# A change to a kernel

A Trainium2 kernel in Tile. Each change is traced through the code before it is run; then its result is given, and at the end why.

## The inputs

From the reference program:

~~~python
kernel_name = 'mk_sandwich_d1_jaxref_r4_4ece8e'
~~~

The reference program's inputs, by name, type and shape:

~~~text
L0_attn_x: float32 [16, 512, 256]
L0_attn_in_proj_w: float32 [1288, 256]
L0_attn_conv_w: float32 [768, 4]
L0_attn_conv_b: float32 [768]
L0_attn_dt_bias: float32 [8]
L0_attn_A_log: float32 [8]
L0_attn_D: float32 [8]
L0_attn_norm_w: float32 [512]
L0_attn_out_proj_w: float32 [256, 512]
L0_ffn_W1: float32 [1024, 256]
L0_ffn_b1: float32 [1024]
L0_ffn_W2: float32 [256, 1024]
L0_ffn_b2: float32 [256]
~~~

## The kernel

This version passes the check below.

~~~python
from contextlib import ExitStack
import concourse.bass as bass
import concourse.tile as tile
from concourse import mybir
from concourse.masks import make_identity
from concourse._compat import with_exitstack
F32 = mybir.dt.float32
AF = mybir.ActivationFunctionType
ALU = mybir.AluOpType
AX = mybir.AxisListType
PSUM = bass.MemoryType.PSUM
P = 128
L = 512
NC = L // P
DM = 256
DI = 512
NST = 128
NH = 8
HD = 64
CONV = DI + 2 * NST
NCV = CONV // P
DPROJ = 2 * DI + 2 * NST + NH
FF = 1024
NF = FF // P
EPS = 1e-5
ATANH = [1.0 / k for k in (17, 15, 13, 11, 9, 7, 5, 3)]
@with_exitstack
def mamba_ffn_kernel(
    ctx: ExitStack,
    tc: tile.TileContext,
    x: bass.AP,
    w_in: bass.AP,
    conv_w: bass.AP,
    conv_b: bass.AP,
    dt_bias: bass.AP,
    a_log: bass.AP,
    d_skip: bass.AP,
    norm_w: bass.AP,
    w_out: bass.AP,
    w1: bass.AP,
    b1: bass.AP,
    w2: bass.AP,
    b2: bass.AP,
    out: bass.AP,
):
    nc = tc.nc
    NB = x.shape[0]
    const = ctx.enter_context(tc.tile_pool(name="const", bufs=1))
    io = ctx.enter_context(tc.tile_pool(name="io", bufs=4))
    sa = ctx.enter_context(tc.tile_pool(name="sa", bufs=2))
    three = ctx.enter_context(tc.tile_pool(name="three", bufs=3))
    one = ctx.enter_context(tc.tile_pool(name="one", bufs=1))
    big = ctx.enter_context(tc.tile_pool(name="big", bufs=4))
    sb = ctx.enter_context(tc.tile_pool(name="sb", bufs=2))
    small = ctx.enter_context(tc.tile_pool(name="small", bufs=3))
    ps_a = ctx.enter_context(tc.tile_pool(name="ps_a", bufs=2, space=PSUM))
    ps_tr = ctx.enter_context(tc.tile_pool(name="ps_tr", bufs=2, space=PSUM))
    ps_y = ctx.enter_context(tc.tile_pool(name="ps_y", bufs=2, space=PSUM))
    ps_c = ctx.enter_context(tc.tile_pool(name="ps_c", bufs=2, space=PSUM))
    xin = {}
    def load_x(b):
        xt = io.tile([P, NC, DM], F32, tag="xin", name=f"xin_{b}")
        nc.sync.dma_start(xt, x[b].rearrange("(c p) d -> p c d", p=P))
        xin[b] = xt
    load_x(0)
    ident = const.tile([P, P], F32)
    make_identity(nc, ident)
    ones = const.tile([P, P], F32)
    nc.gpsimd.memset(ones, 1.0)
    incl = const.tile([P, P], F32)
    nc.gpsimd.affine_select(
        out=incl, in_=ones, compare_op=ALU.is_ge, fill=0.0, base=0,
        pattern=[[1, P]], channel_multiplier=-1,
    )
    after = const.tile([P, P], F32)
    nc.gpsimd.affine_select(
        out=after, in_=ones, compare_op=ALU.is_gt, fill=0.0, base=0,
        pattern=[[-1, P]], channel_multiplier=1,
    )
    mhalf = const.tile([P, NC], F32)
    nc.gpsimd.memset(mhalf, -0.5)
    win_sb = const.tile([P, 2, DPROJ], F32)
    win_v = w_in.rearrange("(k p) n -> p k n", p=P)
    nc.sync.dma_start(win_sb[:, :, DI : DI + CONV], win_v[:, :, DI : DI + CONV])
    cw_sb = const.tile([P, NCV, 4], F32)
    nc.scalar.dma_start(cw_sb, conv_w)
    cb_sb = const.tile([P, NCV], F32)
    nc.scalar.dma_start(cb_sb, conv_b)
    nc.sync.dma_start(win_sb[:, :, 0:DI], win_v[:, :, 0:DI])
    nc.sync.dma_start(win_sb[:, :, DI + CONV :], win_v[:, :, DI + CONV :])
    dtb = const.tile([P, NH], F32)
    nc.scalar.dma_start(dtb, dt_bias.partition_broadcast(P))
    alog = const.tile([P, NH], F32)
    nc.scalar.dma_start(alog, a_log.partition_broadcast(P))
    dsk = const.tile([P, NH], F32)
    nc.scalar.dma_start(dsk, d_skip.partition_broadcast(P))
    nw_sb = const.tile([P, DI // P], F32)
    nc.scalar.dma_start(nw_sb, norm_w)
    b1_sb = const.tile([P, NF], F32)
    nc.scalar.dma_start(b1_sb, b1)
    b2_sb = const.tile([P, DM], F32)
    nc.scalar.dma_start(b2_sb, b2.partition_broadcast(P))
    wo_sb = const.tile([P, DI // P, DM], F32)
    nc.sync.dma_start(wo_sb, w_out.rearrange("(k p) n -> p k n", p=P))
    w1_sb = const.tile([P, 2, FF], F32)
    nc.sync.dma_start(w1_sb, w1.rearrange("(k p) n -> p k n", p=P))
    w2_sb = const.tile([P, NF, DM], F32)
    nc.sync.dma_start(w2_sb, w2.rearrange("(k p) n -> p k n", p=P))
    negA = const.tile([P, NH], F32)
    nc.scalar.activation(negA, alog, AF.Exp)
    nc.vector.tensor_scalar_mul(negA, negA, -1.0)
    def fold_norm():
        for k in range(DI // P):
            nc.vector.tensor_scalar_mul(wo_sb[:, k, :], wo_sb[:, k, :], nw_sb[:, k : k + 1])
    def ternary(w, n):
        part = small.tile([P, 1], F32, tag="tpart", name=f"tpart_{n}")
        nc.vector.tensor_reduce(part, w, AX.XY, ALU.add, apply_absolute_value=True)
        tot = ps_tr.tile([P, 512], F32, tag="tr", name=f"ttot_{n}")
        nc.tensor.matmul(tot[:, 0:1], ones, part, start=True, stop=True)
        half = small.tile([P, 1], F32, tag="thalf", name=f"thalf_{n}")
        nc.vector.tensor_scalar(half, tot[:, 0:1], 1.0 / (DM * FF), 1e-8, ALU.mult, ALU.max)
        nc.vector.tensor_scalar_mul(half, half, 0.5)
        nhalf = small.tile([P, 1], F32, tag="tnhalf", name=f"tnhalf_{n}")
        nc.vector.tensor_scalar_mul(nhalf, half, -1.0)
        flat = w.rearrange("p k n -> p (k n)")
        for q in range(2):
            wq = flat[:, q * 1024 : (q + 1) * 1024]
            low = one.tile([P, 1024], F32, tag="r", name=f"tlow_{n}_{q}")
            nc.vector.tensor_scalar(low, wq, nhalf, None, ALU.is_lt)
            nc.vector.scalar_tensor_tensor(low, wq, half, low, ALU.is_gt, ALU.subtract)
            nc.vector.tensor_sub(low, low, wq)
            nc.vector.tensor_add(wq, wq, low)
    def row_stats(src, name):
        st = small.tile([P, NC, 6], F32, tag="st", name=f"st_{name}")
        mv = small.tile([P, NC, 2], F32, tag="mv", name=f"mv_{name}")
        for c in range(NC):
            nc.vector.bn_stats(st[:, c, :], src[:, c, :])
            nc.vector.bn_aggr(mv[:, c, :], st[:, c, :])
        rs = small.tile([P, NC], F32, tag="rs", name=f"rs_{name}")
        nc.vector.tensor_scalar_add(rs, mv[:, :, 1], EPS)
        nc.gpsimd.tensor_tensor(rs, rs, mhalf, ALU.pow)
        return mv, rs
    def normalized(dst, src, name):
        mv, rs = row_stats(src, name)
        for c in range(NC):
            nc.vector.tensor_scalar(
                dst[:, c, :], src[:, c, :], mv[:, c, 0:1], rs[:, c : c + 1],
                ALU.subtract, ALU.mult,
            )
    def transposed(dst, src, name):
        for k in range(2):
            pt = ps_tr.tile([P, 512], F32, tag="tr", name=f"pt_{name}_{k}")
            for c in range(NC):
                nc.tensor.transpose(
                    pt[:, c * P : (c + 1) * P], src[:, c, k * P : (k + 1) * P], ident
                )
            nc.scalar.copy(dst[:, k, :], pt)
    def heads(t):
        return t.rearrange("p (h d) -> p h d", h=NH)
    def stage_a(b):
        if b + 1 < NB:
            load_x(b + 1)
        x1 = three.tile([P, NC, DM], F32, tag="x1", name=f"x1_{b}")
        normalized(x1, xin[b], f"a{b}")
        x1T = one.tile([P, 2, L], F32, tag="x1T", name=f"x1T_{b}")
        transposed(x1T, x1, f"a{b}")
        yield 0.9
        pdt = ps_tr.tile([P, 512], F32, tag="tr", name=f"pdt_{b}")
        for c in range(NC):
            for k in range(2):
                nc.tensor.matmul(
                    pdt[:, c * NH : (c + 1) * NH],
                    x1T[:, k, c * P : (c + 1) * P],
                    win_sb[:, k, DI + CONV :],
                    start=(k == 0), stop=(k == 1),
                )
        dt = sa.tile([P, NC, NH], F32, tag="dt", name=f"dt_{b}")
        nc.vector.tensor_tensor(
            dt, pdt[:, 0 : NC * NH].rearrange("p (c h) -> p c h", c=NC),
            dtb.unsqueeze(1).to_broadcast([P, NC, NH]), ALU.add,
        )
        yield 1.7
        xbc = sa.tile([P, NCV, L], F32, tag="xbc", name=f"xbc_{b}")
        zs = three.tile([P, NC, DI], F32, tag="zs", name=f"zs_{b}")
        seqs[b] = dict(x1=x1, dt=dt, xbc=xbc, zs=zs)
        for m in range(NCV):
            pm = ps_a.tile([P, L], F32, tag="a", name=f"pm_{b}_{m}")
            for k in range(2):
                nc.tensor.matmul(
                    pm, win_sb[:, k, DI + m * P : DI + (m + 1) * P], x1T[:, k, :],
                    start=(k == 0), stop=(k == 1),
                )
            cv = sb.tile([P, L], F32, tag="cv", name=f"cv_{b}_{m}", bufs=3)
            nc.scalar.activation(cv, pm, AF.Copy, scale=cw_sb[:, m, 3:4])
            for j in range(1, 4):
                nc.vector.scalar_tensor_tensor(
                    cv[:, j:], pm[:, 0 : L - j], cw_sb[:, m, 3 - j : 4 - j], cv[:, j:],
                    ALU.mult, ALU.add,
                )
            yield 1.7
            if m < NC:
                pz = ps_a.tile([P, L], F32, tag="a", name=f"pz_{b}_{m}")
                for k in range(2):
                    nc.tensor.matmul(
                        pz, x1T[:, k, m * P : (m + 1) * P], win_sb[:, k, 0:DI],
                        start=(k == 0), stop=(k == 1),
                    )
                nc.scalar.activation(zs[:, m, :], pz, AF.Silu)
            nc.scalar.activation(xbc[:, m, :], cv, AF.Silu, bias=cb_sb[:, m : m + 1])
            if m < NC:
                yield 1.7
    def stage_b1(b):
        dt = seqs[b]["dt"]
        e = small.tile([P, NC, NH], F32, tag="sp_e", name=f"sp_e_{b}")
        nc.vector.scalar_tensor_tensor(e, dt, -1.0, dt, ALU.mult, ALU.max)
        nc.scalar.activation(e, e, AF.Exp, scale=-1.0)
        z = small.tile([P, NC, NH], F32, tag="sp_z", name=f"sp_z_{b}")
        nc.vector.tensor_scalar_add(z, e, 2.0)
        nc.vector.reciprocal(z, z)
        nc.vector.tensor_mul(z, z, e)
        nc.vector.tensor_mul(e, z, z)
        acc = small.tile([P, NC, NH], F32, tag="sp_a", name=f"sp_a_{b}")
        nc.vector.tensor_scalar_mul(acc, e, ATANH[0])
        for k in ATANH[1:]:
            nc.vector.scalar_tensor_tensor(acc, acc, k, e, ALU.add, ALU.mult)
        nc.vector.scalar_tensor_tensor(acc, acc, 1.0, z, ALU.add, ALU.mult)
        nc.vector.tensor_scalar_max(dt, dt, 0.0)
        nc.vector.scalar_tensor_tensor(dt, acc, 2.0, dt, ALU.mult, ALU.add)
        a = small.tile([P, NC, NH], F32, tag="a", name=f"a_{b}")
        nc.vector.tensor_tensor(a, dt, negA.unsqueeze(1).to_broadcast([P, NC, NH]), ALU.mult)
        pd = ps_tr.tile([P, 512], F32, tag="tr", name=f"pd_{b}")
        W = NC * NH
        af = a.rearrange("p c h -> p (c h)")
        for i, tri in enumerate((incl, after, ones)):
            nc.tensor.matmul(pd[:, i * W : (i + 1) * W], tri, af, start=True, stop=True)
        dec = small.tile([P, 3, NC, NH], F32, tag="dec", name=f"dec_{b}")
        nc.scalar.activation(dec.rearrange("p i c h -> p (i c h)"), pd[:, 0 : 3 * W], AF.Exp)
        yield 0.5
        mts = []
        for c in range(NC):
            n = f"{b}_{c}"
            r = one.tile([P, NH, P], F32, tag="r", name=f"r_{n}")
            nc.gpsimd.tensor_tensor(
                r, incl.unsqueeze(1).to_broadcast([P, NH, P]),
                a[:, c, :].unsqueeze(2).to_broadcast([P, NH, P]), ALU.mult,
            )
            mt = big.tile([P, NH, P], F32, tag="mt", name=f"mt_{n}")
            for q in range(2):
                hs = slice(4 * q, 4 * q + 4)
                pe = ps_a.tile([P, 512], F32, tag="a", name=f"pe_{n}_{q}")
                nc.tensor.matmul(
                    pe, after, r[:, hs, :].rearrange("p h t -> p (h t)"), start=True, stop=True
                )
                nc.scalar.activation(mt[:, hs, :].rearrange("p h t -> p (h t)"), pe, AF.Exp)
                yield 0.85
            mts.append(mt)
        seqs[b].update(dec=dec, mts=mts)
    def stage_b2(b):
        s = seqs[b]
        dt, xbc, zs, dec, mts = s["dt"], s["xbc"], s["zs"], s["dec"], s["mts"]
        def over_d(t):
            return t.unsqueeze(2).to_broadcast([P, NH, HD])
        ss = small.tile([P, NC], F32, tag="ss", name=f"ss_{b}")
        def prepare(c):
            n = f"{b}_{c}"
            tok = slice(c * P, (c + 1) * P)
            px = ps_tr.tile([P, 512], F32, tag="tr", name=f"px_{n}")
            for m in range(4):
                nc.tensor.transpose(px[:, m * P : (m + 1) * P], xbc[:, m, tok], ident)
            xdt = sb.tile([P, DI], F32, tag="xdt", name=f"xdt_{n}")
            nc.vector.tensor_tensor(heads(xdt), heads(px), over_d(dt[:, c, :]), ALU.mult)
            xd = sb.tile([P, DI], F32, tag="xd", name=f"xd_{n}")
            nc.vector.tensor_tensor(heads(xd), heads(px), over_d(dsk), ALU.mult)
            pg = ps_tr.tile([P, 512], F32, tag="tr", name=f"pg_{n}")
            nc.tensor.matmul(pg[:, 0:P], xbc[:, 4, tok], xbc[:, 5, tok], start=True, stop=True)
            nc.tensor.transpose(pg[:, P : 2 * P], xbc[:, 4, tok], ident)
            cbt = sb.tile([P, P], F32, tag="cbt", name=f"cbt_{n}")
            nc.vector.tensor_tensor(cbt, pg[:, 0:P], incl, ALU.mult)
            bT = xend = None
            if c < NC - 1:
                bT = sb.tile([P, P], F32, tag="bT", name=f"bT_{n}")
                nc.vector.tensor_copy(bT, pg[:, P : 2 * P])
                xend = sb.tile([P, DI], F32, tag="xend", name=f"xend_{n}")
                nc.gpsimd.tensor_tensor(
                    heads(xend), heads(xdt), over_d(dec[:, 1, c, :]), ALU.mult
                )
            nc.vector.tensor_tensor(
                mts[c], mts[c], cbt.unsqueeze(1).to_broadcast([P, NH, P]), ALU.mult
            )
            return xdt, xd, bT, xend
        state = None
        ready = prepare(0)
        yield 0.8
        for c in range(NC):
            n = f"{b}_{c}"
            tok = slice(c * P, (c + 1) * P)
            xdt, xd, bT, xend = ready
            if c < NC - 1:
                pst = ps_y.tile([P, DI], F32, tag="y", name=f"pst_{n}")
                nc.tensor.matmul(pst, bT, xend, start=True, stop=True)
                nstate = sb.tile([P, DI], F32, tag="state", name=f"state_{n}")
                if c == 0:
                    nc.vector.tensor_copy(nstate, pst)
                else:
                    nc.gpsimd.tensor_tensor(
                        heads(nstate), heads(state), over_d(dec[:, 2, c, :]), ALU.mult
                    )
                    nc.vector.tensor_tensor(nstate, pst, nstate, ALU.add)
                yield 0.9
                ready = prepare(c + 1)
                yield 0.8
            py = ps_y.tile([P, DI], F32, tag="y", name=f"py_{n}")
            for h in range(NH):
                nc.tensor.matmul(
                    py[:, h * HD : (h + 1) * HD], mts[c][:, h, :], xdt[:, h * HD : (h + 1) * HD],
                    start=True, stop=True,
                )
            y = sb.tile([P, DI], F32, tag="yt", name=f"y_{n}")
            nc.vector.tensor_tensor(y, py, xd, ALU.add)
            yield 1.7
            if c > 0:
                pi = ps_y.tile([P, DI], F32, tag="y", name=f"pi_{n}")
                nc.tensor.matmul(pi, xbc[:, 5, tok], state, start=True, stop=True)
                yi = one.tile([P, DI], F32, tag="yi", name=f"yi_{n}")
                nc.vector.tensor_tensor(heads(yi), heads(pi), over_d(dec[:, 0, c, :]), ALU.mult)
                nc.vector.tensor_tensor(y, y, yi, ALU.add)
            nc.gpsimd.tensor_tensor(zs[:, c, :], y, zs[:, c, :], ALU.mult)
            sq = one.tile([P, DI], F32, tag="sq", name=f"sq_{n}")
            nc.scalar.activation(sq, zs[:, c, :], AF.Square, accum_out=ss[:, c : c + 1])
            if c < NC - 1:
                state = nstate
            if c > 0:
                yield 0.9
        rms = small.tile([P, NC], F32, tag="rms", name=f"rms_{b}")
        nc.vector.tensor_scalar(rms, ss, 1.0 / DI, EPS, ALU.mult, ALU.add)
        nc.gpsimd.tensor_tensor(rms, rms, mhalf, ALU.pow)
        s["rms"] = rms
    def stage_c1(b):
        s = seqs[b]
        g, rms, x1 = s["zs"], s["rms"], s["x1"]
        att = one.tile([P, NC, DM], F32, tag="att", name=f"att_{b}")
        for c in range(NC):
            pt = ps_tr.tile([P, 512], F32, tag="tr", name=f"pgt_{b}_{c}")
            for k in range(4):
                nc.tensor.transpose(
                    pt[:, k * P : (k + 1) * P], g[:, c, k * P : (k + 1) * P], ident
                )
            gT = sb.tile([P, 4, P], F32, tag="gT", name=f"gT_{b}_{c}")
            nc.scalar.copy(gT.rearrange("p k t -> p (k t)"), pt)
            yield 0.5
            po = ps_c.tile([P, L], F32, tag="c", name=f"po_{b}_{c}")
            for k in range(4):
                nc.tensor.matmul(
                    po[:, 0:DM], gT[:, k, :], wo_sb[:, k, :], start=(k == 0), stop=(k == 3)
                )
            nc.vector.scalar_tensor_tensor(
                att[:, c, :], po[:, 0:DM], rms[:, c : c + 1], x1[:, c, :], ALU.mult, ALU.add
            )
            yield 1.7
        x2 = one.tile([P, NC, DM], F32, tag="x2", name=f"x2_{b}")
        normalized(x2, att, f"c{b}")
        nc.vector.tensor_tensor(x2, x2, xin[b], ALU.add)
        yield 3.0
        x3 = one.tile([P, NC, DM], F32, tag="att", name=f"x3_{b}")
        normalized(x3, x2, f"f{b}")
        yield 3.0
        x3T = one.tile([P, 2, L], F32, tag="x3T", name=f"x3T_{b}")
        transposed(x3T, x3, f"f{b}")
        s.update(x2=x2, x3T=x3T)
        yield 0.9
    def stage_c2(b):
        s = seqs.pop(b)
        x2, x3T = s["x2"], s["x3T"]
        hT = one.tile([P, NF, L], F32, tag="hT", name=f"hT_{b}")
        for f in range(NF):
            ph = ps_c.tile([P, L], F32, tag="c", name=f"ph_{b}_{f}")
            for k in range(2):
                nc.tensor.matmul(
                    ph, w1_sb[:, k, f * P : (f + 1) * P], x3T[:, k, :],
                    start=(k == 0), stop=(k == 1),
                )
            nc.scalar.activation(hT[:, f, :], ph, AF.Gelu, bias=b1_sb[:, f : f + 1])
            yield 1.7
        o = one.tile([P, NC, DM], F32, tag="o", name=f"o_{b}")
        for c in range(NC):
            pf = ps_c.tile([P, L], F32, tag="c", name=f"pf_{b}_{c}")
            for f in range(NF):
                nc.tensor.matmul(
                    pf[:, 0:DM], hT[:, f, c * P : (c + 1) * P], w2_sb[:, f, :],
                    start=(f == 0), stop=(f == NF - 1),
                )
                if f == NF // 2 - 1:
                    yield 1.7
            nc.vector.tensor_tensor(o[:, c, :], pf[:, 0:DM], b2_sb, ALU.add)
            yield 1.7
        normalized(o, o, f"o{b}")
        nc.gpsimd.tensor_tensor(o, o, x2, ALU.add)
        nc.sync.dma_start(out[b].rearrange("(c p) d -> p c d", p=P), o)
        yield 0.1
    def chain(*stages):
        for st in stages:
            yield from st
    def interleave(*streams):
        live = [[g, w, lo, hi, 0.0] for g, w, lo, hi in streams]
        while live:
            at = [lo + (hi - lo) * done / w for _, w, lo, hi, done in live]
            i = at.index(min(at))
            step = next(live[i][0], None)
            if step is None:
                live.pop(i)
            else:
                live[i][4] += step
    seqs = {}
    A_WORK, B1_WORK, B2_WORK, C1_WORK, C2_WORK = 19.6, 7.3, 15.5, 15.7, 27.3
    with tc.manual_schedule(engines={mybir.EngineType.Activation}):
        interleave((stage_a(0), A_WORK, 0.0, 1.0))
        fold_norm()
        ternary(w1_sb, 1)
        ternary(w2_sb, 2)
        for i in range(NB + 1):
            first, second = [], []
            head = []
            work = 0.0
            if i < NB:
                head.append(stage_b1(i))
                work += B1_WORK
            if i + 1 < NB:
                head.append(stage_a(i + 1))
                work += A_WORK
            if head:
                first.append((chain(*head), work, 0.0, 1.0))
            if i > 0:
                first.append((stage_c1(i - 1), C1_WORK, 0.0, 0.7))
                second.append((stage_c2(i - 1), C2_WORK, 0.0, 1.0))
            if i < NB:
                second.append((stage_b2(i), B2_WORK, 0.0, 0.9))
            interleave(*first)
            interleave(*second)
def kernel(
    L0_attn_x, L0_attn_in_proj_w, L0_attn_conv_w, L0_attn_conv_b, L0_attn_dt_bias, L0_attn_A_log,
    L0_attn_D, L0_attn_norm_w, L0_attn_out_proj_w, L0_ffn_W1, L0_ffn_b1, L0_ffn_W2, L0_ffn_b2,
):
    import numpy as np
    import concourse.bacc as bacc
    from concourse.bass_utils import run_bass_kernel_spmd
    def columns(v):
        return np.asarray(v).reshape(-1, P).T
    laid_out = {
        "x": L0_attn_x,
        "w_in": np.asarray(L0_attn_in_proj_w).T,
        "conv_w": np.asarray(L0_attn_conv_w).reshape(NCV, P, 4).transpose(1, 0, 2),
        "conv_b": columns(L0_attn_conv_b),
        "dt_bias": L0_attn_dt_bias,
        "a_log": L0_attn_A_log,
        "d_skip": L0_attn_D,
        "norm_w": columns(L0_attn_norm_w),
        "w_out": np.asarray(L0_attn_out_proj_w).T,
        "w1": np.asarray(L0_ffn_W1).T,
        "b1": columns(L0_ffn_b1),
        "w2": np.asarray(L0_ffn_W2).T,
        "b2": L0_ffn_b2,
    }
    nc = bacc.Bacc("TRN2", target_bir_lowering=False, num_devices=1)
    arrays, args = {}, []
    for name, v in laid_out.items():
        v = np.ascontiguousarray(v)
        arrays[f"in_{name}"] = v
        args.append(
            nc.dram_tensor(f"in_{name}", v.shape, mybir.dt.from_np(v.dtype), kind="ExternalInput").ap()
        )
    shape = arrays["in_x"].shape
    args.append(nc.dram_tensor("out_0", shape, F32, kind="ExternalOutput").ap())
    with tile.TileContext(nc) as tc:
        mamba_ffn_kernel(tc, *args)
    r = run_bass_kernel_spmd(nc, [arrays], core_ids=[0])
    return r.results[0]["out_0"]
~~~

## The check

Each version is built for the chip and then run in the instruction-level simulator with its race detector on. The run must end, and the outputs must be finite and agree with the reference within bounds. A version can fail by a data race, a semaphore race, a deadlock, NaN or inf, wrong values, a read of memory that it has not written, or a refusal by the build. The simulator fills memory that was never written with NaN and refuses most reads of bytes that still belong to an earlier tile. Tile gives a tile its slot at its first write; tiles of one tag take their slots in the order in which the code first writes them, while other ready work may be reordered; a deadlock over slots is found when the kernel is built.

## Change 1, to the kernel above

~~~diff
--- before.py
+++ after.py
@@ -5,6 +5,7 @@
 from concourse.masks import make_identity
 from concourse._compat import with_exitstack
 F32 = mybir.dt.float32
+BF16 = mybir.dt.bfloat16
 AF = mybir.ActivationFunctionType
 ALU = mybir.AluOpType
 AX = mybir.AxisListType
@@ -46,13 +47,14 @@
     nc = tc.nc
     NB = x.shape[0]
     const = ctx.enter_context(tc.tile_pool(name="const", bufs=1))
-    io = ctx.enter_context(tc.tile_pool(name="io", bufs=4))
+    io = ctx.enter_context(tc.tile_pool(name="io", bufs=3))
     sa = ctx.enter_context(tc.tile_pool(name="sa", bufs=2))
     three = ctx.enter_context(tc.tile_pool(name="three", bufs=3))
     one = ctx.enter_context(tc.tile_pool(name="one", bufs=1))
     big = ctx.enter_context(tc.tile_pool(name="big", bufs=4))
     sb = ctx.enter_context(tc.tile_pool(name="sb", bufs=2))
     small = ctx.enter_context(tc.tile_pool(name="small", bufs=3))
+    dram = ctx.enter_context(tc.tile_pool(name="dram", bufs=2, space=bass.MemoryType.DRAM))
     ps_a = ctx.enter_context(tc.tile_pool(name="ps_a", bufs=2, space=PSUM))
     ps_tr = ctx.enter_context(tc.tile_pool(name="ps_tr", bufs=2, space=PSUM))
     ps_y = ctx.enter_context(tc.tile_pool(name="ps_y", bufs=2, space=PSUM))
@@ -62,7 +64,8 @@
         xt = io.tile([P, NC, DM], F32, tag="xin", name=f"xin_{b}")
         nc.sync.dma_start(xt, x[b].rearrange("(c p) d -> p c d", p=P))
         xin[b] = xt
-    load_x(0)
+    for b in range(min(3, NB)):
+        load_x(b)
     ident = const.tile([P, P], F32)
     make_identity(nc, ident)
     ones = const.tile([P, P], F32)
@@ -77,6 +80,19 @@
         out=after, in_=ones, compare_op=ALU.is_gt, fill=0.0, base=0,
         pattern=[[-1, P]], channel_multiplier=1,
     )
+    euler = const.tile([P, NC * NH], F32)
+    nc.gpsimd.memset(euler, 2.718281828459045)
+    rhs_e = const.tile([P, NC, NH, P], BF16)
+    nc.vector.memset(rhs_e.rearrange("p c h t -> p (c h t)"), 0.0)
+    for j in range(3):
+        for c in range(NC):
+            nc.gpsimd.affine_select(
+                out=rhs_e[:, c], in_=rhs_e[:, c], compare_op=ALU.not_equal, fill=-1.0, base=-j,
+                pattern=[[-3, NH], [0, P]], channel_multiplier=1,
+            )
+    lhs_e = const.tile([P, NC, P], BF16)
+    nc.vector.memset(lhs_e, 0.0)
+    nc.vector.memset(lhs_e[0:27], 1.0)
     mhalf = const.tile([P, NC], F32)
     nc.gpsimd.memset(mhalf, -0.5)
     win_sb = const.tile([P, 2, DPROJ], F32)
@@ -123,9 +139,10 @@
         nhalf = small.tile([P, 1], F32, tag="tnhalf", name=f"tnhalf_{n}")
         nc.vector.tensor_scalar_mul(nhalf, half, -1.0)
         flat = w.rearrange("p k n -> p (k n)")
+        work = one.tile([P, NF, L], F32, tag="hT", name=f"tlow_{n}")
         for q in range(2):
             wq = flat[:, q * 1024 : (q + 1) * 1024]
-            low = one.tile([P, 1024], F32, tag="r", name=f"tlow_{n}_{q}")
+            low = work[:, 2 * q : 2 * q + 2, :].rearrange("p f t -> p (f t)")
             nc.vector.tensor_scalar(low, wq, nhalf, None, ALU.is_lt)
             nc.vector.scalar_tensor_tensor(low, wq, half, low, ALU.is_gt, ALU.subtract)
             nc.vector.tensor_sub(low, low, wq)
@@ -158,8 +175,6 @@
     def heads(t):
         return t.rearrange("p (h d) -> p h d", h=NH)
     def stage_a(b):
-        if b + 1 < NB:
-            load_x(b + 1)
         x1 = three.tile([P, NC, DM], F32, tag="x1", name=f"x1_{b}")
         normalized(x1, xin[b], f"a{b}")
         x1T = one.tile([P, 2, L], F32, tag="x1T", name=f"x1T_{b}")
@@ -180,10 +195,31 @@
             dtb.unsqueeze(1).to_broadcast([P, NC, NH]), ALU.add,
         )
         yield 1.7
+        W = NC * NH
+        df = dt.rearrange("p c h -> p (c h)")
+        e = small.tile([P, W], F32, tag="sp_e", name=f"sp_e_{b}")
+        nc.vector.scalar_tensor_tensor(e, df, -1.0, df, ALU.mult, ALU.min)
+        nc.gpsimd.tensor_tensor(e, euler, e, ALU.pow)
+        z = small.tile([P, W], F32, tag="sp_z", name=f"sp_z_{b}")
+        nc.vector.tensor_scalar_add(z, e, 2.0)
+        nc.vector.reciprocal(z, z)
+        nc.vector.tensor_mul(z, z, e)
+        nc.vector.tensor_mul(e, z, z)
+        acc = small.tile([P, W], F32, tag="sp_a", name=f"sp_a_{b}")
+        nc.vector.tensor_scalar_mul(acc, e, ATANH[0])
+        for k in ATANH[1:]:
+            nc.vector.scalar_tensor_tensor(acc, acc, k, e, ALU.add, ALU.mult)
+        nc.vector.scalar_tensor_tensor(acc, acc, 1.0, z, ALU.add, ALU.mult)
+        nc.vector.tensor_scalar_max(df, df, 0.0)
+        nc.vector.scalar_tensor_tensor(df, acc, 2.0, df, ALU.mult, ALU.add)
+        a = small.tile([P, NC, NH], F32, tag="a", name=f"a_{b}")
+        nc.vector.tensor_tensor(a, dt, negA.unsqueeze(1).to_broadcast([P, NC, NH]), ALU.mult)
         xbc = sa.tile([P, NCV, L], F32, tag="xbc", name=f"xbc_{b}")
         zs = three.tile([P, NC, DI], F32, tag="zs", name=f"zs_{b}")
         seqs[b] = dict(x1=x1, dt=dt, xbc=xbc, zs=zs)
         for m in range(NCV):
+            if m == 4:
+                sums_of(b, a)
             pm = ps_a.tile([P, L], F32, tag="a", name=f"pm_{b}_{m}")
             for k in range(2):
                 nc.tensor.matmul(
@@ -209,52 +245,54 @@
             nc.scalar.activation(xbc[:, m, :], cv, AF.Silu, bias=cb_sb[:, m : m + 1])
             if m < NC:
                 yield 1.7
-    def stage_b1(b):
-        dt = seqs[b]["dt"]
-        e = small.tile([P, NC, NH], F32, tag="sp_e", name=f"sp_e_{b}")
-        nc.vector.scalar_tensor_tensor(e, dt, -1.0, dt, ALU.mult, ALU.max)
-        nc.scalar.activation(e, e, AF.Exp, scale=-1.0)
-        z = small.tile([P, NC, NH], F32, tag="sp_z", name=f"sp_z_{b}")
-        nc.vector.tensor_scalar_add(z, e, 2.0)
-        nc.vector.reciprocal(z, z)
-        nc.vector.tensor_mul(z, z, e)
-        nc.vector.tensor_mul(e, z, z)
-        acc = small.tile([P, NC, NH], F32, tag="sp_a", name=f"sp_a_{b}")
-        nc.vector.tensor_scalar_mul(acc, e, ATANH[0])
-        for k in ATANH[1:]:
-            nc.vector.scalar_tensor_tensor(acc, acc, k, e, ALU.add, ALU.mult)
-        nc.vector.scalar_tensor_tensor(acc, acc, 1.0, z, ALU.add, ALU.mult)
-        nc.vector.tensor_scalar_max(dt, dt, 0.0)
-        nc.vector.scalar_tensor_tensor(dt, acc, 2.0, dt, ALU.mult, ALU.add)
-        a = small.tile([P, NC, NH], F32, tag="a", name=f"a_{b}")
-        nc.vector.tensor_tensor(a, dt, negA.unsqueeze(1).to_broadcast([P, NC, NH]), ALU.mult)
-        pd = ps_tr.tile([P, 512], F32, tag="tr", name=f"pd_{b}")
+    def sums_of(b, a):
         W = NC * NH
         af = a.rearrange("p c h -> p (c h)")
+        pd = ps_tr.tile([P, 512], F32, tag="tr", name=f"pd_{b}")
         for i, tri in enumerate((incl, after, ones)):
             nc.tensor.matmul(pd[:, i * W : (i + 1) * W], tri, af, start=True, stop=True)
+        nc.tensor.matmul(pd[0:W, 3 * W : 3 * W + P], af, incl, start=True, stop=True)
+        sums = small.tile([P, 3, W], F32, tag="sums", name=f"sums_{b}")
+        nc.vector.tensor_copy(sums.rearrange("p i w -> p (i w)"), pd[:, 0 : 3 * W])
+        cum = pd[0:W, 3 * W : 3 * W + P]
+        cp = small.tile([W, 3, P], BF16, tag="cp", name=f"cp_{b}", bufs=1)
+        rest = small.tile([W, P], F32, tag="cr", name=f"cr_{b}", bufs=1)
+        nc.vector.tensor_copy(cp[:, 0, :], cum)
+        nc.vector.tensor_sub(rest, cum, cp[:, 0, :])
+        nc.vector.tensor_copy(cp[:, 1, :], rest)
+        nc.vector.tensor_sub(cp[:, 2, :], rest, cp[:, 1, :])
+        away = dram.tile([NC, NH, 3, P], BF16, tag="away", name=f"away_{b}")
+        nc.sync.dma_start(away.rearrange("c h j t -> (c h) j t"), cp)
+        nc.sync.dma_start(
+            lhs_e[0:24], away.rearrange("c h j t -> (h j) c t")
+        )
+        nc.sync.dma_start(
+            rhs_e[24:27].rearrange("j c h t -> j (c h) t"),
+            away.rearrange("c h j t -> j (c h) t"),
+        )
+        seqs[b]["sums"] = sums
+    def stage_b1(b):
+        s = seqs[b]
         dec = small.tile([P, 3, NC, NH], F32, tag="dec", name=f"dec_{b}")
-        nc.scalar.activation(dec.rearrange("p i c h -> p (i c h)"), pd[:, 0 : 3 * W], AF.Exp)
-        yield 0.5
+        nc.scalar.activation(
+            dec.rearrange("p i c h -> p (i c h)"), s["sums"].rearrange("p i w -> p (i w)"), AF.Exp
+        )
         mts = []
         for c in range(NC):
             n = f"{b}_{c}"
-            r = one.tile([P, NH, P], F32, tag="r", name=f"r_{n}")
-            nc.gpsimd.tensor_tensor(
-                r, incl.unsqueeze(1).to_broadcast([P, NH, P]),
-                a[:, c, :].unsqueeze(2).to_broadcast([P, NH, P]), ALU.mult,
-            )
             mt = big.tile([P, NH, P], F32, tag="mt", name=f"mt_{n}")
             for q in range(2):
                 hs = slice(4 * q, 4 * q + 4)
                 pe = ps_a.tile([P, 512], F32, tag="a", name=f"pe_{n}_{q}")
                 nc.tensor.matmul(
-                    pe, after, r[:, hs, :].rearrange("p h t -> p (h t)"), start=True, stop=True
+                    pe, lhs_e[:, c, :],
+                    rhs_e[:, c, hs, :].rearrange("p h t -> p (h t)"),
+                    start=True, stop=True,
                 )
                 nc.scalar.activation(mt[:, hs, :].rearrange("p h t -> p (h t)"), pe, AF.Exp)
-                yield 0.85
+                yield 0.25
             mts.append(mt)
-        seqs[b].update(dec=dec, mts=mts)
+        s.update(dec=dec, mts=mts)
     def stage_b2(b):
         s = seqs[b]
         dt, xbc, zs, dec, mts = s["dt"], s["xbc"], s["zs"], s["dec"], s["mts"]
@@ -284,8 +322,8 @@
                 nc.gpsimd.tensor_tensor(
                     heads(xend), heads(xdt), over_d(dec[:, 1, c, :]), ALU.mult
                 )
-            nc.vector.tensor_tensor(
-                mts[c], mts[c], cbt.unsqueeze(1).to_broadcast([P, NH, P]), ALU.mult
+            nc.vector.scalar_tensor_tensor(
+                mts[c], mts[c], 1.0, cbt.unsqueeze(1).to_broadcast([P, NH, P]), ALU.min, ALU.mult
             )
             return xdt, xd, bT, xend
         state = None
@@ -325,8 +363,7 @@
                 nc.vector.tensor_tensor(heads(yi), heads(pi), over_d(dec[:, 0, c, :]), ALU.mult)
                 nc.vector.tensor_tensor(y, y, yi, ALU.add)
             nc.gpsimd.tensor_tensor(zs[:, c, :], y, zs[:, c, :], ALU.mult)
-            sq = one.tile([P, DI], F32, tag="sq", name=f"sq_{n}")
-            nc.scalar.activation(sq, zs[:, c, :], AF.Square, accum_out=ss[:, c : c + 1])
+            nc.scalar.activation(y, zs[:, c, :], AF.Square, accum_out=ss[:, c : c + 1])
             if c < NC - 1:
                 state = nstate
             if c > 0:
@@ -360,6 +397,8 @@
         x2 = one.tile([P, NC, DM], F32, tag="x2", name=f"x2_{b}")
         normalized(x2, att, f"c{b}")
         nc.vector.tensor_tensor(x2, x2, xin[b], ALU.add)
+        if b + 3 < NB:
+            load_x(b + 3)
         yield 3.0
         x3 = one.tile([P, NC, DM], F32, tag="att", name=f"x3_{b}")
         normalized(x3, x2, f"f{b}")
@@ -411,7 +450,7 @@
             else:
                 live[i][4] += step
     seqs = {}
-    A_WORK, B1_WORK, B2_WORK, C1_WORK, C2_WORK = 19.6, 7.3, 15.5, 15.7, 27.3
+    A_WORK, B1_WORK, B2_WORK, C1_WORK, C2_WORK = 19.6, 2.0, 15.5, 15.7, 27.3
     with tc.manual_schedule(engines={mybir.EngineType.Activation}):
         interleave((stage_a(0), A_WORK, 0.0, 1.0))
         fold_norm()
~~~

### Trace

1. The diff, in order.
 - `BF16` name. `io` goes from 4 to 3 bufs. A DRAM pool `dram` with 2 bufs. `load_x` runs for up to three batches at the start.
 - Constants `euler` [128,32] F32, `rhs_e` [128,4,8,128] BF16 and `lhs_e` [128,4,128] BF16.
 - `ternary` scratch moves from tag `r` to tag `hT`.
 - `stage_a` loses `load_x(b + 1)` and gains the softplus, `a`, and `sums_of` at `m == 4`.
 - `sums_of`: one more matmul into `pd`, tiles `sums`, `cp`, `cr`, `away`, and three DMAs.
 - `stage_b1`: `r` is gone, `pe` comes from `lhs_e` and `rhs_e`.
 - `stage_b2`: a min with 1.0, and Square writes into `y`; tag `sq` is gone.
 - `stage_c1` loads batch `b + 3`. `B1_WORK` changes.

2. Input loads. Slots: xin_0, xin_1 and xin_2 take the three. `load_x(b + 3)` follows `nc.vector.tensor_tensor(x2, x2, xin[b], ALU.add)`, the last read of xin_b, so the slot's last reader precedes the new writer in the code. Is xin_3 present for `stage_a(3)`? That stage runs at i=2; `stage_c1(0)` ran at i=1. In general stage_a(i+1) needs the load from stage_c1(i-2), made at i-1. Present each trip; with NB below 3 the `min` holds.

3. Selector rows. `affine_select` evaluates p - j - 3h and fills -1.0 where it is zero. j=0 gives p=0,3,..,21; j=2 gives p=2,..,23. Rows 24 to 127 would need h=8 and stay zero. So `rhs_e[3h+j, c, h, :]` is -1 over every c. `lhs_e` is zero, then rows 0 to 26 are 1. Every byte is written before the matmul reads all 128 rows, so no NaN times zero arises. The memsets start at partition 0, and the copies that start at partition 24 are DMAs.

4. The cumulative sum. `nc.tensor.matmul(pd[0:W, 3 * W : 3 * W + P], af, incl, ...)` has lhsT [128,32] and rhs [128,128]; the output is 32 partitions, columns 96 to 223 of one bank. It holds sum over k<=t of a[k,w], w = c*8+h. Its start flag clears written bits of the first quadrant only; the three earlier products were single-matmul groups, complete, and the Trainium skill's PSUM page says bits are cleared, not data. The values survive.

5. The split. `cp[:,0]` is bf16 of cum, `rest` the remainder, then the next two pieces. Three bf16 pieces carry about 24 bits. Each vector operation takes only one PSUM input. Outputs are SBUF, so the 4-byte PSUM write rule does not apply.

6. The DRAM trip. `away` [4,8,3,128] viewed `(c h) j t` matches `cp` [32,3,128]. For `lhs_e[0:24]`, h has stride 384 and j 128, so (h j) merges at 128 with 24 entries, c stride 3072. Row 3h+j therefore holds piece j of head h, the same row as the selector. For rows 24 to 26, j has stride 128 and (c h) stride 384, shape [3,32,128] on both sides. The dtypes agree, so no cast falls on a sync DMA. Could the two loads pass the store, since the skill's DMA page says a queue does not order them? All accesses are to a pool tile, whose read-after-write Tile tracks with semaphores. Ordered.

7. The result of the matmul. pe[s,h,t] = -cum[h,s] + cum[h,t], the sum of a over s<k<=t, what `after` with `r` gave for t>=s. For t<s the old value was 0; the new one is positive, since a is negative. exp may then be huge or inf. Does inf survive? `mts[c], mts[c], 1.0, cbt..., ALU.min, ALU.mult` takes the min first: 1 times the masked 0 of `cbt`. No inf*0 is formed, and `mts` is read by matmuls only after `prepare`. An inf may stand inside `mt` between the two; whether it does depends on `A_log` and dt values not printed.

8. Reuse of `lhs_e` and `rhs_e`, single copies. The DMAs of batch i+1 come from `stage_a(i + 1)`, chained after `stage_b1(i)`; all eight `pe` matmuls of batch i precede in the code. Write-after-read is tracked, and the next reader is `stage_b1(i+1)` in the next trip. For batch 0, `stage_a(0)` runs alone first. No crossing.

9. Softplus move. `e` = min(-dt, dt) = -|dt|; `euler` pow e on GpSimd gives exp(-|dt|), SBUF only. The series and `dt` update match the old ones. `negA` is written before any stage. `seqs[b]` exists before `sums_of` stores into it; the function is defined before the generators run.

10. Slots. `work` tiles tlow_1, tlow_2 then hT_0 share one 16 KiB slot; q=0 uses f 0..1, q=1 f 2..3, 1024 elements each. No tlow is read after its ternary. `sums` has three slots for at most two live batches. `cp` and `cr` with one slot are freed by vector reads and the store. `pd` needs only vector readers, so the fixed Activation order holds no cycle on `ps_tr`. For `y`, GpSimd reads it before Square overwrites it; a tracked hazard.

11. SBUF in bytes per partition.
 - const 34,208 + 128 + 8,192 + 1,024 = 43,552.
 - io 12,288. sa 24,832. three 36,864.
 - one: x1T, att, x2, x3T, o at 4,096 each, hT 16,384, yi 2,048 = 38,912.
 - big 16,384. sb 32,768.
 - small: 3 x 1,600 + 768 + 512 = 6,080.
 The sum is 211,680. The skill's SBUF page leaves about 208 KiB. It fits by about 1,200, with small tiles rounded up to 32 bytes. Before it was 210,144, a growth of 1,536.

12. Operands. The `pe` matmul takes bf16 on both sides with 512 fp32 columns, one bank. `scalar_tensor_tensor` inputs both start at partition 0. `affine_select` in place on bf16 is a GpSimd SBUF operation, with a zero step only in its index pattern.

13. Weighing. Indices, orders and space close. The riskiest new access is the store to `away` followed by loads into the single `lhs_e` and `rhs_e`, closed by Tile's tracking and by `chain(*head)`. Residual doubt lies in the thin space margin and in a transient inf in `mt`, which the `ALU.min` line removes before use. The forecast is a pass.

Verdict before the run: it passes the check (chance of passing: 74 in 100).

### Result

The version produced NaN or inf.

~~~text
NonfiniteError: dt.float32@pe_0_0_0_382_set:[[512, 128], [1, 512]]_acted has 23 nonfinite elements, 0.03509521484375%
~~~

## Trying a fix

Steps 7 and 13 left this fault open as a transient inf in `mt`. The message counts 23 nonfinite elements in the activated `pe_0_0_0`, a [128, 512] tile, so the Exp in `stage_b1` is refused before the `ALU.min` line runs. The exponent has to be capped at 0 first.

~~~diff
--- before.py
+++ after.py
@@ -290,4 +290,5 @@
                     start=True, stop=True,
                 )
+                nc.vector.tensor_scalar(pe, pe, 0.0, None, ALU.min)
                 nc.scalar.activation(mt[:, hs, :].rearrange("p h t -> p (h t)"), pe, AF.Exp)
                 yield 0.25
~~~

With `pe` at most 0, every Exp result lies in 0 to 1. Kept entries, t >= s, have sums that are never positive apart from rounding, so they keep their values; `cbt` masks the rest. The new Vector step reads one PSUM tensor and writes fp32 in place, with no extra tile or byte. It waits only on the matmul, so the fixed Activation order gains no cycle. A later hidden fault, such as in the reload of `lhs_e`, is the remaining risk. Chance of passing: 88 in 100.

The patched version passed the check.

The pass confirms that the overflow was at the masked positions and that outputs stay within the bounds; the patched version was not run on a chip. The patch removes the reported inf: each exponent is at most 0 before Exp. It leaves what the program computes as it was apart from rounding, because capping the exponent at 0 and capping its Exp at 1.0 give the same factor, so it mainly quiets the check. It gives up Exp starting straight after the matmul, since a Vector step now stands between them. `ALU.min` with 1.0 is left with nothing to cap.

## Why change 1 failed

The deciding rule is the check's and the message's: a nonfinite activation result fails, even if later bounded. In the passing kernel, `after` times the `incl`-masked `r` left 0 for t <= s and negative sums elsewhere.

Likely only the checker objects: `ALU.min` with 1.0 precedes the multiplication by the zeros of `cbt`, so the code forms no inf times 0. On a chip: not run.

The trace in hindsight. Step 7 held the cause and closed it wrongly. It wrote that an inf "may stand inside `mt` between the two", then relied on `ALU.min` before use. It assumed that only the values left after the cap count, though the check lists "NaN or inf" as a failure besides its demand on the outputs. Step 13 repeated this with "which the `ALU.min` line removes before use".

Step 7 also left the size to unprinted inputs without an estimate. Softplus at 0 is about 0.693; with a_log 0, 127 steps give 88.0, just under the fp32 exp limit near 88.7, so ordinary values could cross it. The `ALU.min` itself marks that positive exponents were expected.

The recount of step 11 agrees: 211,680 bytes now, 210,144 before. The column range 96 to 223 in step 4 and the row map in step 6 also agree. The patched version adds no tile, and its pass showed no second fault.

To carry over. When a mask is moved from before an exponential to after it, work out how large the exponent can become at the masked positions, bound it there where it can overflow, and treat an overflow there as a failure of a check that inspects the activation's result, even if a later min hides it.
